# A change to a kernel

A Trainium2 kernel in raw Bass. Each change is traced through the code before it is run; then its result is given, and at the end why.

## The inputs

The reference program's inputs, by name, type and shape:

~~~text
dense_ctx: float32 [1024, 16]
ids: int32 [1024, 32]
tbl_0: float32 [12500, 16]
tbl_1: float32 [125000, 16]
tbl_2: float32 [12500, 16]
tbl_3: float32 [12500, 16]
tbl_4: float32 [1000, 16]
tbl_5: float32 [1250, 16]
tbl_6: float32 [1250, 16]
tbl_7: float32 [1250, 16]
tbl_8: float32 [125000, 16]
tbl_9: float32 [1250, 16]
tbl_10: float32 [1250, 16]
tbl_11: float32 [1250, 16]
tbl_12: float32 [1000, 16]
tbl_13: float32 [1000, 16]
tbl_14: float32 [12500, 16]
tbl_15: float32 [1000, 16]
tbl_16: float32 [1000, 16]
tbl_17: float32 [125000, 16]
tbl_18: float32 [1000, 16]
tbl_19: float32 [1000, 16]
tbl_20: float32 [12500, 16]
tbl_21: float32 [12500, 16]
tbl_22: float32 [1250, 16]
tbl_23: float32 [1250, 16]
tbl_24: float32 [1000, 16]
tbl_25: float32 [12500, 16]
tbl_26: float32 [125000, 16]
tbl_27: float32 [12500, 16]
tbl_28: float32 [12500, 16]
tbl_29: float32 [1000, 16]
tbl_30: float32 [1000, 16]
tbl_31: float32 [125000, 16]
W_top1: float32 [208, 512]
b_top1: float32 [512]
W_top2: float32 [512, 256]
b_top2: float32 [256]
W_top3: float32 [256, 1]
L0_rec_W0: float32 [32, 32, 64]
L0_rec_W1: float32 [32, 64, 64]
L0_rec_W2: float32 [32, 64, 64]
~~~

## The kernel

This version passes the check below.

~~~python
from contextlib import ExitStack
import concourse.bass as bass
from concourse import mybir
F32 = mybir.dt.float32
I32 = mybir.dt.int32
ALU = mybir.AluOpType
ACT = mybir.ActivationFunctionType
AX_X = mybir.AxisListType.X
P = 128
BATCH = 1024
FIELDS = 32
DIM = 16
HK = 64
LAYERS = 3
TILES = BATCH // P
PAIRS = 2 * TILES
D_CHUNK = 4
CHUNK = D_CHUNK * P
WIDE = 2 * CHUNK
ROWS = FIELDS * DIM
STEPS = FIELDS // 2
Q = P // FIELDS
SHIFT_TILES = 4
WRAP = Q * SHIFT_TILES
ROW_TILES = ROWS // P
POOL_STEPS = {(0, 1): (3, 7, 11, 15), (0, 2): (3, 7, 11), (1, 1): (3, 7, 11, 15), (1, 2): (3, 7, 11)}
POOL_STEPS_FIRST = {(0, 1): (), (0, 2): (), (1, 1): (7, 15), (1, 2): (5, 11)}
PHASES = tuple(POOL_STEPS)
DVE_RING, POOL_RING = 5, 2
GATHERS = {(0, 2): range(0, 4), (1, 1): range(4, 16), (1, 2): range(16, 20), (0, 1): range(20, FIELDS)}
GATHERED_AFTER = {(0, 1): (2, 2, 2, 6), (0, 2): (0, 0, 4), (1, 1): (2, 2, 2, 6), (1, 2): (1, 1, 2)}
L0_EARLY = {8: (0,), 10: (1,)}
L0_LATE = (2, 3)
BLOCK = 4
BLOCKS = STEPS // BLOCK
H1, H2 = 512, 256
HALF = 512
REST = HK + DIM
MLP_LOADS = 16 * 6
def pool_steps(it, h, layer):
    first = isinstance(it, int) and it == 0
    return (POOL_STEPS_FIRST if first else POOL_STEPS)[h, layer]
def dve_steps(it, h, layer):
    return tuple(t for t in range(STEPS) if t not in pool_steps(it, h, layer))
def in_tile(steps, it, h, layer):
    return sum(len(steps(it, *phase)) for phase in PHASES[:PHASES.index((h, layer))])
def made_before(steps, it, h, layer):
    whole = [sum(len(steps(i, *phase)) for phase in PHASES) for i in (0, 1)]
    if isinstance(it, int) and it == 0:
        return in_tile(steps, it, h, layer)
    return whole[1] * (it - 1) + (whole[0] + in_tile(steps, it, h, layer))
for _ring, _steps in ((DVE_RING, dve_steps), (POOL_RING, pool_steps)):
    assert all(sum(len(_steps(i, *phase)) for phase in PHASES) % _ring == 0 for i in (0, 1))
def cin_tower(nc, dense_ctx, ids, tables, w_top1, b_top1, w_top2, b_top2, w_top3,
              w0_ab, w0_ba, w0_diag, w1, w2, ident, out):
    with ExitStack() as ctx:
        def sb(name, shape, dt=F32):
            return ctx.enter_context(nc.sbuf_tensor(name, shape, dt))
        def psum(name, shape):
            return ctx.enter_context(nc.psum_tensor(name, shape, F32))
        def sem(name):
            return ctx.enter_context(nc.semaphore(name))
        x0_rows = nc.dram_tensor("x0_rows", (TILES * (FIELDS + WRAP), DIM * P), F32, kind="Internal").ap()
        x0_wide = sb("x0_wide", [P, 6, BLOCK * WIDE])
        dve_ring = sb("dve_ring", [P, DVE_RING, WIDE])
        pool_ring = sb("pool_ring", [P, POOL_RING, WIDE])
        l0_ring = sb("l0_ring", [P, SHIFT_TILES, WIDE])
        gathered = sb("gathered", [P, ROWS])
        x0_t = sb("x0_t", [P, ROW_TILES, P])
        x0_rot = sb("x0_rot", [P, WIDE])
        x0_shift = sb("x0_shift", [P, SHIFT_TILES, WIDE])
        squares = sb("squares", [FIELDS, WIDE])
        x_sb = [sb(f"x_sb{l}", [P, WIDE]) for l in range(2)]
        layer_out = sb("layer_out", [P, LAYERS, 2, CHUNK])
        z_half = sb("z_half", [P, P])
        z_low = sb("z_low", [HK, P])
        features = sb("features", [P, 2, BATCH])
        w0_sb = sb("w0_sb", [P, SHIFT_TILES, HK])
        w0d_sb = sb("w0d_sb", [FIELDS, HK])
        w_sb = [sb(f"w_sb{l}", [P, STEPS, HK]) for l in (1, 2)]
        ident_sb = sb("ident_sb", [P, P])
        idx = sb("idx", [P, FIELDS], I32)
        dense = sb("dense", [P, TILES, DIM])
        acc = [psum(f"acc{i}", [P, CHUNK]) for i in range(2)]
        x_ps = [psum(f"x_ps{l}", [P, WIDE]) for l in range(2)]
        x0_rot_ps = psum("x0_rot_ps", [P, WIDE])
        w0b_sb = pool_ring[:, 1, 0:SHIFT_TILES * HK].rearrange("p (t k) -> p t k", k=HK)
        free0 = x0_wide[:, 0:2, :].rearrange("p a n -> p (a n)")
        free1 = x0_wide[:, 2:4, :].rearrange("p a n -> p (a n)")
        taken = [0]
        def mlp(n, rows=P):
            taken[0] += n
            return free0[0:rows, taken[0] - n:taken[0]]
        wt1 = mlp(2 * H1).rearrange("p (c j) -> p c j", c=2)
        wt2 = mlp(H1 // P * H2).rearrange("p (c j) -> p c j", j=H2)
        wt3 = mlp(H2 // P)
        b1 = mlp(H1 // P)
        b2 = mlp(H2 // P)
        y_sb = mlp(BATCH, 1)
        h1 = free1[:, 0:H1 // P * BATCH].rearrange("p (c n) -> p c n", n=BATCH)
        h2 = free1[:, H1 // P * BATCH:(H1 + H2) // P * BATCH].rearrange("p (c n) -> p c n", n=BATCH)
        weights = sem("weights")
        weights_b = sem("weights_b")
        w0_added = sem("w0_added")
        idx_loaded = sem("idx_loaded")
        first_gathered = [sem(f"first_gathered{j}") for j in range(ROW_TILES)]
        rows_gathered = sem("rows_gathered")
        turned_made = sem("turned_made")
        x0_t_made = sem("x0_t_made")
        x0_staged = sem("x0_staged")
        rot_loaded = sem("rot_loaded")
        shift_loaded = sem("shift_loaded")
        rot_ps_made = sem("rot_ps_made")
        squares_made = sem("squares_made")
        x0_loaded = [sem(f"x0_loaded{i}") for i in range(6)]
        l0_made = sem("l0_made")
        l0_used = sem("l0_used")
        dve_made = sem("dve_made")
        dve_used = sem("dve_used")
        pool_made = sem("pool_made")
        pool_used = sem("pool_used")
        layer_done = [sem(f"layer_done{l}") for l in range(LAYERS)]
        x_ps_made = [sem(f"x_ps_made{l}") for l in range(2)]
        x_sb_made = [sem(f"x_sb_made{l}") for l in range(2)]
        layer_out_made = sem("layer_out_made")
        z_half_made = sem("z_half_made")
        z_low_made = sem("z_low_made")
        z_made = sem("z_made")
        dense_loaded = sem("dense_loaded")
        mlp_loaded = sem("mlp_loaded")
        dense_turned = sem("dense_turned")
        dense_made = sem("dense_made")
        mlp_done = sem("mlp_done")
        h1_made = sem("h1_made")
        h2_made = sem("h2_made")
        y_made = sem("y_made")
        y_written = sem("y_written")
        def out_count(layer, p):
            if layer == 0:
                return 1 if isinstance(p, int) and p == 0 else 3 * p
            if isinstance(p, int) and p == PAIRS - 1:
                return 3 * p + (2 if layer == 1 else 3)
            return 3 * p + (2 if layer == 1 else 4)
        def block_slot(h, block):
            return 2 * h + block if block < 2 else 2 + block
        def block_loads(it, h, block):
            return 32 * (it + 1) if block < 2 else 32 * (2 * it + h + 1)
        def staged(tile):
            first = 16 * (ROW_TILES + WRAP * DIM // P)
            return first + 32 * tile
        def rows_of(tile):
            return x0_rows[bass.ts(tile, FIELDS + WRAP), :]
        def turned(j):
            first = j % 2 * CHUNK + j // 2 * P
            return x0_rot_ps[:, first:first + P]
        def x0_step(h, t):
            return x0_wide[:, block_slot(h, t // BLOCK), (t % BLOCK) * WIDE:(t % BLOCK + 1) * WIDE]
        def iterations(eng, body):
            body(0)
            with eng.Fori(1, TILES - 2) as it:
                body(it)
            body(TILES - 2)
            body(TILES - 1)
        def there(it, ahead):
            return not isinstance(it, int) or it + ahead < TILES
        block = ctx.enter_context(nc.Block())
        @block.sync
        def _(sp):
            def load_idx(tile):
                sp.dma_start(idx[:], ids[bass.ts(tile, P), :]).then_inc(idx_loaded, 16)
            def stage(tile, parts):
                rows = rows_of(tile).rearrange("f (d b) -> (f d) b", b=P).rearrange("(j p) b -> p j b", p=P)
                for first, src in ((0, parts), (ROW_TILES, [j for j in parts if j < WRAP * DIM // P])):
                    if src:
                        dst = rows[:, first + src[0]:first + src[-1] + 1, :]
                        sp.dma_start(dst, x0_t[:, src[0]:src[-1] + 1, :]).then_inc(x0_staged, 16)
            def load_block(tile, h, blk):
                slot = block_slot(h, blk)
                rows = rows_of(tile)[2 * BLOCK * blk:2 * BLOCK * (blk + 1), h * WIDE:(h + 1) * WIDE]
                rows = rows.rearrange("(t a) n -> a t n", a=2)
                for a in range(2):
                    dst = x0_wide[a * HK:(a + 1) * HK, slot, :].rearrange("p (t n) -> p t n", n=WIDE)
                    src = rows[a].unsqueeze(0).broadcast_to([HK, BLOCK, WIDE])
                    sp.dma_start(dst, src).then_inc(x0_loaded[slot], 16)
            def load_rot(tile, h):
                for q in range(Q):
                    rows = rows_of(tile)[q:q + FIELDS, h * WIDE:(h + 1) * WIDE]
                    sp.dma_start(x0_rot[q * FIELDS:(q + 1) * FIELDS, :], rows).then_inc(rot_loaded, 16)
            def load_shift(tile, h):
                for q in range(Q):
                    rows = rows_of(tile)[Q:, h * WIDE:(h + 1) * WIDE]
                    row = rows.ap[0][0]
                    src = bass.AP(rows.tensor, rows.offset, [[row, FIELDS], [Q * row, SHIFT_TILES], list(rows.ap[1])])
                    sp.dma_start(x0_shift[q * FIELDS:(q + 1) * FIELDS, :, :], src).then_inc(shift_loaded, 16)
            def block_read(it, h, blk):
                def through(steps):
                    return made_before(steps, it, h, 2) + sum(t < BLOCK * (blk + 1) for t in steps(it, h, 2))
                sp.wait_ge(dve_made, through(dve_steps))
                sp.nop(nofuse=True)
                if not isinstance(it, int) or through(pool_steps) > 0:
                    sp.wait_ge(pool_made, through(pool_steps))
            load_idx(0)
            sp.dma_start(dense[:], dense_ctx.rearrange("(t p) f -> p t f", p=P)).then_inc(dense_loaded, 16)
            sp.dma_start(ident_sb[:], ident).then_inc(weights, 16)
            sp.dma_start(w0_sb[:], w0_ab).then_inc(weights, 16)
            sp.dma_start(w0d_sb[:], w0_diag).then_inc(weights, 16)
            sp.dma_start(w_sb[0][:], w1.rearrange("m h k -> (m h) k").rearrange("(t p) k -> p t k", p=P)).then_inc(weights, 16)
            sp.dma_start(w_sb[1][:], w2.rearrange("m h k -> (m h) k").rearrange("(t p) k -> p t k", p=P)).then_inc(weights, 16)
            sp.dma_start(w0b_sb[:], w0_ba).then_inc(weights_b, 16)
            for j in range(ROW_TILES):
                sp.wait_ge(x0_t_made, j + 1)
                stage(0, [j])
                sp.wait_ge(x0_staged, 16 * (j + 1 + min(j + 1, WRAP * DIM // P)))
                if j < ROW_TILES - 1:
                    load_block(0, 0, j)
            load_idx(1)
            load_rot(0, 0)
            load_shift(0, 0)
            load_block(0, 0, ROW_TILES - 1)
            sp.wait_ge(squares_made, 1)
            load_rot(0, 1)
            sp.wait_ge(l0_made, SHIFT_TILES)
            load_shift(0, 1)
            load_block(0, 1, 0)
            load_block(0, 1, 1)
            def body(it):
                for h in range(2):
                    p = 2 * it + h
                    if there(it, 1):
                        if h == 0:
                            sp.wait_ge(x0_t_made, ROW_TILES + it + 1)
                            stage(it + 1, list(range(ROW_TILES)))
                            if there(it, 2):
                                sp.wait_ge(rows_gathered, 16 * FIELDS * (it + 1))
                                load_idx(it + 2)
                            sp.wait_ge(x0_staged, staged(it + 1))
                            sp.nop(nofuse=True)
                        sp.wait_ge(squares_made, p + 2)
                        sp.nop(nofuse=True)
                        load_rot(it + 1, h)
                        sp.wait_ge(l0_made, SHIFT_TILES * (p + 2))
                        sp.nop(nofuse=True)
                        load_shift(it + 1, h)
                    if h == 0 or there(it, 1):
                        for blk in (2, 3):
                            block_read(it, h, blk)
                            load_block(it + h, 1 - h, blk)
                    if there(it, 1):
                        for blk in (0, 1):
                            block_read(it, h, blk)
                            load_block(it + 1, h, blk)
            iterations(sp, body)
            sp.dma_start(wt1[:, 0, :], w_top1[0:P, :]).then_inc(mlp_loaded, 16)
            sp.dma_start(wt1[0:REST, 1, :], w_top1[P:, :]).then_inc(mlp_loaded, 16)
            sp.dma_start(wt2, w_top2.rearrange("(c p) j -> p c j", p=P)).then_inc(mlp_loaded, 16)
            sp.dma_start(wt3, w_top3).then_inc(mlp_loaded, 16)
            sp.dma_start(b1, b_top1).then_inc(mlp_loaded, 16)
            sp.dma_start(b2, b_top2).then_inc(mlp_loaded, 16)
            sp.wait_ge(y_made, BATCH // HALF)
            sp.dma_start(out.rearrange("n a -> a n"), y_sb).then_inc(y_written, 16)
            sp.wait_ge(y_written, 16)
        @block.gpsimd
        def _(pool):
            def gather(fields, first=False):
                for f in fields:
                    pool.indirect_dma_start(
                        gathered[:, f * DIM:(f + 1) * DIM], None, tables[f],
                        bass.IndirectOffsetOnAxis(ap=idx[:, f:f + 1], axis=0)).then_inc(
                            first_gathered[f * DIM // P] if first else rows_gathered, 16)
            def phase(it, h, layer):
                p = 2 * it + h
                steps = pool_steps(it, h, layer)
                first = isinstance(it, int) and it == 0
                fields = list(GATHERS[h, layer])
                if not there(it, 1 if (h, layer) == (0, 1) else 2) or (first and (h, layer) == (0, 1)):
                    fields = []
                late = (h, layer) == (0, 2)
                for i, t in enumerate(steps):
                    n = made_before(pool_steps, it, h, layer) + i
                    if i == 0:
                        pool.wait_ge(x_sb_made[layer - 1], 4 * p + 4)
                    if layer == 1:
                        pool.wait_ge(x0_loaded[block_slot(h, t // BLOCK)], block_loads(it, h, t // BLOCK))
                    if not isinstance(n, int) or n >= POOL_RING:
                        pool.wait_ge(pool_used, n - POOL_RING + 1)
                    slot = (in_tile(pool_steps, it, h, layer) + i) % POOL_RING
                    nc.gpsimd.tensor_tensor(pool_ring[:, slot, :], x0_step(h, t), x_sb[layer - 1][:],
                                            ALU.mult).then_inc(pool_made, 1)
                    if not late and len(steps) == len(GATHERED_AFTER[h, layer]):
                        share = GATHERED_AFTER[h, layer][i]
                        gather(fields[:share])
                        fields = fields[share:]
                if fields and late:
                    pool.wait_ge(idx_loaded, 16 * (it + 3))
                    pool.wait_ge(turned_made, ROW_TILES * (it + 2))
                    pool.nop(nofuse=True)
                gather(fields)
            pool.wait_ge(idx_loaded, 16)
            gather(range(FIELDS), first=True)
            pool.wait_ge(idx_loaded, 32)
            pool.wait_ge(turned_made, ROW_TILES)
            gather(range(FIELDS))
            def body(it):
                for h, layer in PHASES:
                    phase(it, h, layer)
            iterations(pool, body)
        @block.scalar
        def _(act):
            def take_turned(tile):
                act.wait_ge(turned_made, ROW_TILES * (tile + 1))
                act.wait_ge(x0_staged, staged(tile - 1))
                rows = x0_rot_ps[:].rearrange("p (k s b) -> p s k b", k=2, b=P)[:, 0:ROW_TILES // 2]
                nc.scalar.copy(x0_t[:].rearrange("p (s k) b -> p s k b", k=2), rows).then_inc(x0_t_made, 1)
            def take_x0(p):
                act.wait_ge(rot_loaded, 16 * Q * (p + 1))
                if not isinstance(p, int) or p > 0:
                    act.wait_ge(l0_made, SHIFT_TILES * p)
                    act.wait_ge(layer_done[0], p)
                nc.scalar.copy(x0_rot_ps[:], x0_rot[:]).then_inc(rot_ps_made, 1)
                nc.scalar.activation(squares[:], x0_rot[0:FIELDS, :], ACT.Square).then_inc(squares_made, 1)
            def finish(layer, p, h, tile):
                a = acc[h]
                act.wait_ge(layer_done[layer], p + 1)
                if layer < 2:
                    for c in range(2):
                        for half in range(2):
                            nc.scalar.activation(x_ps[layer][half * HK:(half + 1) * HK, c * CHUNK:(c + 1) * CHUNK],
                                                 a[c * HK:(c + 1) * HK, :], ACT.Relu).then_inc(x_ps_made[layer], 1)
                if not isinstance(tile, int) or tile > 0:
                    act.wait_ge(z_half_made, LAYERS * (tile - 1) + (layer + 1))
                nc.scalar.activation(layer_out[:, layer, h, :], a[:], ACT.Relu).then_inc(layer_out_made, 1)
                if layer < 2:
                    act.wait_ge(layer_out_made, out_count(layer, p))
                    for c in range(2):
                        for half in range(2):
                            nc.scalar.copy(x_sb[layer][half * HK:(half + 1) * HK, c * CHUNK:(c + 1) * CHUNK],
                                           layer_out[c * HK:(c + 1) * HK, layer, h, :]).then_inc(x_sb_made[layer], 1)
            def lower(layer, tile):
                act.wait_ge(z_half_made, LAYERS * tile + (layer + 1))
                if not isinstance(tile, int) or tile + layer > 0:
                    act.wait_ge(z_made, LAYERS * tile + layer)
                nc.scalar.copy(z_low[:], z_half[HK:P, :]).then_inc(z_low_made, 1)
            act.wait_ge(dense_turned, 1)
            for c in range(2):
                nc.scalar.copy(features[HK:REST, 1, c * CHUNK:(c + 1) * CHUNK],
                               x0_rot_ps[0:DIM, c * CHUNK:(c + 1) * CHUNK]).then_inc(dense_made, 1)
            for j in range(ROW_TILES):
                act.wait_ge(turned_made, j + 1)
                nc.scalar.copy(x0_t[:, j, :], turned(j)).then_inc(x0_t_made, 1)
            take_x0(0)
            finish(0, 0, 0, 0)
            def body(it):
                for h in range(2):
                    p = 2 * it + h
                    if h == 0 or there(it, 1):
                        take_x0(p + 1)
                    finish(1, p, h, it)
                    if h == 1:
                        lower(0, it)
                    elif not (isinstance(it, int) and it == 0):
                        lower(2, it - 1)
                    if h == 0:
                        finish(0, p + 1, 1, it)
                        if there(it, 1):
                            take_turned(it + 1)
                    elif there(it, 1):
                        finish(0, p + 1, 0, it + 1)
                    if h == 1:
                        lower(1, it)
                    finish(2, p, h, it)
            iterations(act, body)
            lower(2, TILES - 1)
            done = 0
            for width, bias, dst, made in ((H1, b1, h1, h1_made), (H2, b2, h2, h2_made)):
                for n in range(BATCH // HALF):
                    for j in range(width // P):
                        bank = x_ps[done % 4 // 2][:, done % 2 * CHUNK:(done % 2 + 1) * CHUNK]
                        done += 1
                        act.wait_ge(mlp_done, done)
                        nc.scalar.activation(dst[:, j, n * HALF:(n + 1) * HALF], bank, ACT.Relu,
                                             bias=bias[:, j:j + 1]).then_inc(made, 1)
            for n in range(BATCH // HALF):
                done += 1
                act.wait_ge(mlp_done, done)
                nc.scalar.copy(y_sb[:, n * HALF:(n + 1) * HALF], acc[n][32 * n:32 * n + 1, :]).then_inc(y_made, 1)
        @block.vector
        def _(dve):
            def products(it, h, layer, between):
                p = 2 * it + h
                for i, t in enumerate(dve_steps(it, h, layer)):
                    n = made_before(dve_steps, it, h, layer) + i
                    if i == 0:
                        dve.wait_ge(x_ps_made[layer - 1], 4 * p + 4)
                    if layer == 1 and t % BLOCK == 0:
                        dve.wait_ge(x0_loaded[block_slot(h, t // BLOCK)], block_loads(it, h, t // BLOCK))
                    if not isinstance(n, int) or n >= DVE_RING:
                        dve.wait_ge(dve_used, n - DVE_RING + 1)
                    slot = (in_tile(dve_steps, it, h, layer) + i) % DVE_RING
                    nc.vector.tensor_tensor(dve_ring[:, slot, :], x0_step(h, t), x_ps[layer - 1][:],
                                            ALU.mult).then_inc(dve_made, 1)
                    if i + 1 in between:
                        between[i + 1]()
            def sum_over_d(layer, tile):
                dve.wait_ge(layer_out_made, out_count(layer, 2 * tile + 1))
                if not isinstance(tile, int) or tile + layer > 0:
                    dve.wait_ge(z_low_made, LAYERS * tile + layer)
                    dve.wait_ge(z_made, LAYERS * tile + layer)
                nc.vector.tensor_reduce(z_half[:],
                                        layer_out[:, layer].rearrange("p h (d b) -> p b (h d)", b=P),
                                        AX_X, ALU.add).then_inc(z_half_made, 1)
            def join_chunks(layer, tile):
                rows = slice(HK, P) if layer == 1 else slice(0, HK)
                dve.wait_ge(z_low_made, LAYERS * tile + (layer + 1))
                nc.vector.tensor_tensor(features[rows, layer // 2, bass.ts(tile, P)], z_half[0:HK, :],
                                        z_low[:], ALU.add).then_inc(z_made, 1)
            def l0_products(p, tiles):
                for t in tiles:
                    if t == 0:
                        dve.wait_ge(rot_ps_made, p + 1)
                        dve.wait_ge(shift_loaded, 16 * Q * (p + 1))
                    if not isinstance(p, int) or p > 0:
                        dve.wait_ge(l0_used, SHIFT_TILES * (p - 1) + (t + 1))
                    nc.vector.tensor_tensor(l0_ring[:, t, :], x0_shift[:, t, :], x0_rot_ps[:],
                                            ALU.mult).then_inc(l0_made, 1)
            dve.wait_ge(weights, 80)
            dve.wait_ge(weights_b, 16)
            nc.vector.tensor_tensor(w0_sb[:, 0:SHIFT_TILES - 1, :], w0_sb[:, 0:SHIFT_TILES - 1, :],
                                    w0b_sb[:, 0:SHIFT_TILES - 1, :], ALU.add).then_inc(w0_added, 1)
            for q in range(1, Q):
                rows = slice(q * FIELDS, (q + 1) * FIELDS)
                nc.vector.tensor_tensor(w0_sb[rows, SHIFT_TILES - 1, :], w0_sb[rows, SHIFT_TILES - 1, :],
                                        w0b_sb[rows, SHIFT_TILES - 1, :], ALU.add).then_inc(w0_added, 1)
            l0_products(0, range(SHIFT_TILES))
            def body(it):
                first = isinstance(it, int) and it == 0
                for h in range(2):
                    p = 2 * it + h
                    ahead = h == 0 or there(it, 1)
                    products(it, h, 1, {i: lambda tiles=tiles: l0_products(p + 1, tiles)
                                        for i, tiles in L0_EARLY.items()} if ahead else {})
                    if h == 1:
                        sum_over_d(0, it)
                    elif not first:
                        sum_over_d(2, it - 1)
                    if ahead:
                        l0_products(p + 1, L0_LATE)
                    if h == 1:
                        products(it, h, 2, {3: lambda: join_chunks(0, it), 6: lambda: sum_over_d(1, it),
                                            10: lambda: join_chunks(1, it)})
                    else:
                        products(it, h, 2, {} if first else {3: lambda: join_chunks(2, it - 1)})
            iterations(dve, body)
            sum_over_d(2, TILES - 1)
            join_chunks(2, TILES - 1)
        @block.tensor
        def _(pe):
            def turn(j):
                nc.tensor.transpose(turned(j), gathered[:, j * P:(j + 1) * P],
                                    ident_sb[:]).then_inc(turned_made, 1)
            def turn_tile(tile):
                pe.wait_ge(rows_gathered, 16 * FIELDS * tile)
                pe.wait_ge(l0_made, 2 * SHIFT_TILES * tile)
                for j in range(ROW_TILES):
                    turn(j)
            def layer0(p, h):
                if not isinstance(p, int) or p > 1:
                    pe.wait_ge(layer_out_made, 3 * p - 2)
                for t in range(SHIFT_TILES):
                    pe.wait_ge(l0_made, SHIFT_TILES * p + t + 1)
                    for c in range(2):
                        last = nc.tensor.matmul(acc[h][c * HK:(c + 1) * HK, :], w0_sb[:, t, :],
                                                l0_ring[:, t, c * CHUNK:(c + 1) * CHUNK], start=(t == 0), stop=False)
                    last.then_inc(l0_used, 1)
                pe.wait_ge(squares_made, p + 1)
                for c in range(2):
                    last = nc.tensor.matmul(acc[h][c * HK:(c + 1) * HK, :], w0d_sb[:],
                                            squares[:, c * CHUNK:(c + 1) * CHUNK], start=False, stop=True)
                last.then_inc(layer_done[0], 1)
            def contract(it, h, layer, between):
                p = 2 * it + h
                pe.wait_ge(layer_out_made, out_count(layer - 1, p))
                i_dve = i_pool = 0
                for t in range(STEPS):
                    if t in pool_steps(it, h, layer):
                        pe.wait_ge(pool_made, made_before(pool_steps, it, h, layer) + i_pool + 1)
                        tile = pool_ring[:, (in_tile(pool_steps, it, h, layer) + i_pool) % POOL_RING, :]
                        used = pool_used
                        i_pool += 1
                    else:
                        pe.wait_ge(dve_made, made_before(dve_steps, it, h, layer) + i_dve + 1)
                        tile = dve_ring[:, (in_tile(dve_steps, it, h, layer) + i_dve) % DVE_RING, :]
                        used = dve_used
                        i_dve += 1
                    for c in range(2):
                        last = nc.tensor.matmul(acc[h][c * HK:(c + 1) * HK, :], w_sb[layer - 1][:, t, :],
                                                tile[:, c * CHUNK:(c + 1) * CHUNK],
                                                start=(t == 0), stop=(t == STEPS - 1))
                    last.then_inc(used, 1)
                    if t == STEPS - 1:
                        n = (i_pool if used is pool_used else i_dve)
                        steps = pool_steps if used is pool_used else dve_steps
                        pe.wait_ge(used, made_before(steps, it, h, layer) + n)
                        pe.sem_inc(layer_done[layer], 1)
                    if t in between:
                        between[t]()
            pe.wait_ge(dense_loaded, 16)
            pe.wait_ge(weights, 80)
            for t in range(TILES):
                last = nc.tensor.matmul(x0_rot_ps[0:DIM, t * P:(t + 1) * P],
                                        dense[:, t, :], ident_sb[:], start=True, stop=True)
            last.then_inc(dense_turned, 1)
            pe.wait_ge(dense_made, 2)
            for j in range(ROW_TILES):
                pe.wait_ge(first_gathered[j], 16 * FIELDS // ROW_TILES)
                if j >= 2:
                    pe.wait_ge(x0_t_made, j - 1)
                turn(j)
            pe.wait_ge(w0_added, Q)
            layer0(0, 0)
            def body(it):
                for h in range(2):
                    p = 2 * it + h
                    ahead = h == 0 or there(it, 1)
                    contract(it, h, 1, {})
                    if ahead:
                        layer0(p + 1, 1 - h)
                    contract(it, h, 2, {3: lambda: turn_tile(it + 1)} if h == 0 and there(it, 1) else {})
            iterations(pe, body)
            pe.wait_ge(mlp_loaded, MLP_LOADS)
            done = 0
            for n in range(BATCH // HALF):
                cols = slice(n * HALF, (n + 1) * HALF)
                pe.wait_ge(z_made, LAYERS * HALF // P * (n + 1))
                for j in range(H1 // P):
                    out_cols = slice(j * P, (j + 1) * P)
                    bank = x_ps[done % 4 // 2][:, done % 2 * CHUNK:(done % 2 + 1) * CHUNK]
                    if done >= 4:
                        pe.wait_ge(h1_made, done - 3)
                    nc.tensor.matmul(bank, wt1[:, 0, out_cols], features[:, 0, cols], start=True, stop=False)
                    nc.tensor.matmul(bank, wt1[0:REST, 1, out_cols], features[0:REST, 1, cols],
                                     start=False, stop=True).then_inc(mlp_done, 1)
                    done += 1
            for n in range(BATCH // HALF):
                cols = slice(n * HALF, (n + 1) * HALF)
                pe.wait_ge(h1_made, H1 // P * (n + 1) if n else 8 - 4)
                for j in range(H2 // P):
                    bank = x_ps[done % 4 // 2][:, done % 2 * CHUNK:(done % 2 + 1) * CHUNK]
                    if done - 3 <= 8:
                        pe.wait_ge(h1_made, done - 3)
                    for c in range(H1 // P):
                        last = nc.tensor.matmul(bank, wt2[:, c, j * P:(j + 1) * P], h1[:, c, cols],
                                                start=(c == 0), stop=(c == H1 // P - 1))
                    last.then_inc(mlp_done, 1)
                    done += 1
            pe.wait_ge(h2_made, H2 // P * BATCH // HALF)
            for c in range(H2 // P):
                for n in range(BATCH // HALF):
                    last = nc.tensor.matmul(acc[n][32 * n:32 * n + 1, :], wt3[:, c:c + 1],
                                            h2[:, c, n * HALF:(n + 1) * HALF],
                                            start=(c == 0), stop=(c == H2 // P - 1))
                    if c == H2 // P - 1:
                        last.then_inc(mlp_done, 1)
def kernel(**inputs):
    import numpy as np
    import concourse.bacc as bacc
    from concourse.bass_utils import run_bass_kernel_spmd
    w0 = np.asarray(inputs["L0_rec_W0"])
    q, m, t = np.meshgrid(np.arange(Q), np.arange(FIELDS), np.arange(SHIFT_TILES), indexing="ij")
    a = ((m + q) % FIELDS).reshape(P, SHIFT_TILES)
    b = ((m + Q * (t + 1)) % FIELDS).reshape(P, SHIFT_TILES)
    arrays = {"w0_ab": w0[a, b], "w0_ba": w0[b, a], "w0_diag": w0[np.arange(FIELDS), np.arange(FIELDS)],
              "ident": np.eye(P, dtype=np.float32)}
    for name in ("b_top1", "b_top2", "W_top3"):
        arrays[name] = np.asarray(inputs[name]).reshape(-1, P).T
    for name in ["dense_ctx", "ids", "W_top1", "W_top2", "L0_rec_W1", "L0_rec_W2"] + \
            [f"tbl_{f}" for f in range(FIELDS)]:
        arrays[name] = np.asarray(inputs[name])
    nc = bacc.Bacc("TRN2", target_bir_lowering=False, num_devices=1)
    ap, feed = {}, {}
    for name, value in arrays.items():
        feed[f"in_{name}"] = np.ascontiguousarray(value)
        ap[name] = nc.dram_tensor(f"in_{name}", value.shape, mybir.dt.from_np(value.dtype), kind="ExternalInput").ap()
    out = nc.dram_tensor("out_y", (BATCH, 1), F32, kind="ExternalOutput").ap()
    cin_tower(nc, ap["dense_ctx"], ap["ids"], [ap[f"tbl_{f}"] for f in range(FIELDS)], ap["W_top1"], ap["b_top1"],
              ap["W_top2"], ap["b_top2"], ap["W_top3"], ap["w0_ab"], ap["w0_ba"], ap["w0_diag"],
              ap["L0_rec_W1"], ap["L0_rec_W2"], ap["ident"], out)
    result = run_bass_kernel_spmd(nc, [feed], core_ids=[0])
    return result.results[0]["out_y"]
~~~

## The check

Each version is built for the chip and then run in the instruction-level simulator with its race detector on. The run must end, and the outputs must be finite and agree with the reference within bounds. A version can fail by a data race, a semaphore race, a deadlock, NaN or inf, wrong values, a read of memory that it has not written, or a refusal by the build. The simulator fills memory that was never written with NaN and refuses most reads of bytes that still belong to an earlier tile.

## Change 1, to the kernel above

~~~diff
--- before.py
+++ after.py
@@ -32,7 +32,7 @@
 L0_EARLY = {8: (0,), 10: (1,)}
 L0_LATE = (2, 3)
 BLOCK = 4
-BLOCKS = STEPS // BLOCK
+FIRST_STEP = {1: 0, 2: 2 * BLOCK}
 H1, H2 = 512, 256
 HALF = 512
 REST = HK + DIM
@@ -153,7 +153,10 @@
         def turned(j):
             first = j % 2 * CHUNK + j // 2 * P
             return x0_rot_ps[:, first:first + P]
-        def x0_step(h, t):
+        def step_at(layer, t):
+            return (FIRST_STEP[layer] + t) % STEPS
+        def x0_step(h, layer, t):
+            t = step_at(layer, t)
             return x0_wide[:, block_slot(h, t // BLOCK), (t % BLOCK) * WIDE:(t % BLOCK + 1) * WIDE]
         def iterations(eng, body):
             body(0)
@@ -193,8 +196,9 @@
                     src = bass.AP(rows.tensor, rows.offset, [[row, FIELDS], [Q * row, SHIFT_TILES], list(rows.ap[1])])
                     sp.dma_start(x0_shift[q * FIELDS:(q + 1) * FIELDS, :, :], src).then_inc(shift_loaded, 16)
             def block_read(it, h, blk):
+                last = (BLOCK * blk - FIRST_STEP[2]) % STEPS + BLOCK
                 def through(steps):
-                    return made_before(steps, it, h, 2) + sum(t < BLOCK * (blk + 1) for t in steps(it, h, 2))
+                    return made_before(steps, it, h, 2) + sum(t < last for t in steps(it, h, 2))
                 sp.wait_ge(dve_made, through(dve_steps))
                 sp.nop(nofuse=True)
                 if not isinstance(it, int) or through(pool_steps) > 0:
@@ -226,10 +230,17 @@
             def body(it):
                 for h in range(2):
                     p = 2 * it + h
+                    if h == 0 or there(it, 1):
+                        block_read(it, h, 2)
+                        load_block(it + h, 1 - h, 2)
+                    if h == 0 and there(it, 1):
+                        sp.wait_ge(x0_t_made, ROW_TILES + it + 1)
+                        stage(it + 1, list(range(ROW_TILES)))
+                    if h == 0 or there(it, 1):
+                        block_read(it, h, 3)
+                        load_block(it + h, 1 - h, 3)
                     if there(it, 1):
                         if h == 0:
-                            sp.wait_ge(x0_t_made, ROW_TILES + it + 1)
-                            stage(it + 1, list(range(ROW_TILES)))
                             if there(it, 2):
                                 sp.wait_ge(rows_gathered, 16 * FIELDS * (it + 1))
                                 load_idx(it + 2)
@@ -241,11 +252,6 @@
                         sp.wait_ge(l0_made, SHIFT_TILES * (p + 2))
                         sp.nop(nofuse=True)
                         load_shift(it + 1, h)
-                    if h == 0 or there(it, 1):
-                        for blk in (2, 3):
-                            block_read(it, h, blk)
-                            load_block(it + h, 1 - h, blk)
-                    if there(it, 1):
                         for blk in (0, 1):
                             block_read(it, h, blk)
                             load_block(it + 1, h, blk)
@@ -284,7 +290,7 @@
                     if not isinstance(n, int) or n >= POOL_RING:
                         pool.wait_ge(pool_used, n - POOL_RING + 1)
                     slot = (in_tile(pool_steps, it, h, layer) + i) % POOL_RING
-                    nc.gpsimd.tensor_tensor(pool_ring[:, slot, :], x0_step(h, t), x_sb[layer - 1][:],
+                    nc.gpsimd.tensor_tensor(pool_ring[:, slot, :], x0_step(h, layer, t), x_sb[layer - 1][:],
                                             ALU.mult).then_inc(pool_made, 1)
                     if not late and len(steps) == len(GATHERED_AFTER[h, layer]):
                         share = GATHERED_AFTER[h, layer][i]
@@ -396,7 +402,7 @@
                     if not isinstance(n, int) or n >= DVE_RING:
                         dve.wait_ge(dve_used, n - DVE_RING + 1)
                     slot = (in_tile(dve_steps, it, h, layer) + i) % DVE_RING
-                    nc.vector.tensor_tensor(dve_ring[:, slot, :], x0_step(h, t), x_ps[layer - 1][:],
+                    nc.vector.tensor_tensor(dve_ring[:, slot, :], x0_step(h, layer, t), x_ps[layer - 1][:],
                                             ALU.mult).then_inc(dve_made, 1)
                     if i + 1 in between:
                         between[i + 1]()
@@ -492,7 +498,7 @@
                         used = dve_used
                         i_dve += 1
                     for c in range(2):
-                        last = nc.tensor.matmul(acc[h][c * HK:(c + 1) * HK, :], w_sb[layer - 1][:, t, :],
+                        last = nc.tensor.matmul(acc[h][c * HK:(c + 1) * HK, :], w_sb[layer - 1][:, step_at(layer, t), :],
                                                 tile[:, c * CHUNK:(c + 1) * CHUNK],
                                                 start=(t == 0), stop=(t == STEPS - 1))
                     last.then_inc(used, 1)
~~~

### Trace

1. The diff, hunk by hunk.
 - `BLOCKS` goes and `FIRST_STEP = {1: 0, 2: 2 * BLOCK}` arrives.
 - `step_at(layer, t)` rotates the step. `x0_step(h, layer, t)` indexes `x0_wide` slots through it.
 - `block_read` gets a rotated bound `last`, feeding the waits on `dve_made` and `pool_made`.
 - SP's `body` is reordered: blocks 2 and 3 are awaited and reloaded first, with `stage(it + 1)` between them. Then come the idx load, the `x0_staged` wait, rot, shift, and blocks 0 and 1.
 - The old loop over blocks 2, 3 after `load_shift` is removed.
 - The Pool and Vector products pass `layer`.
 - The matmul in `contract` indexes `w_sb[layer - 1][:, step_at(layer, t), :]`.

2. `BLOCKS`: no other printed line uses the name. `x0_step` has two callers and both now pass three arguments.

3. Do product and weight still match? For layer 2, t=0 gives step 8, t=7 gives 15, t=8 gives 0 and t=15 gives 7. The product reads x0 step 8 and the matmul reads weight column 8 for the same ring slot. Ring slots still follow unrotated t on all engines. `start=(t == 0)` and `stop=(t == STEPS - 1)` follow loop order, so each accumulation group still opens once. The sum holds the same sixteen terms.

4. `block_read` numbers. Block 2: (8-8)%16+4 = 4. Block 3: 8. Block 0: (0-8)%16+4 = 12. Block 1: 16. Layer 2 reads block 2 at t=0..3, block 3 at 4..7, block 0 at 8..11 and block 1 at 12..15. So each bound covers exactly its own block, on Vector and on Pool (t=3, 7, 11 map to steps 11, 15, 3). For tile 0, h=1, Pool has t=5 and 11, which are step 13 (block 3) and step 3 (block 0). The counts are then made_before 2, giving 2, 3, 4, 4 for blocks 2, 3, 0, 1. All agree.

5. Does layer 2 read a block before it is loaded? Layer 2 has no `x0_loaded` wait. Vector waits in layer 1 at t=0, 4, 8, 12, none of which is a Pool step, so all four blocks are present. Pool at tile 0 reads block 0 in layer 2 without its own wait, but first waits `x_sb_made[1]`. That follows `layer_done[1]`, which follows Vector's layer-1 products. Closed by `pool.wait_ge(x_sb_made[layer - 1], 4 * p + 4)`.

6. Can the new SP order deadlock? At it=0, h=0, SP waits for layer-2 products t<4 of p=0. Those need `x_ps_made[1]` and ring space, both served by Scalar and PE without SP. Next SP waits `x0_t_made` 5. It needs `turn_tile(1)`, run by PE after t=3, with `rows_gathered` 512 (issued up front at it=0) and `l0_made` 8. `l0_made` 8 needs `load_shift(0, 1)`, issued before the loop. `block_read(0, 0, 3)` needs t<8 and depends on nothing later in SP. `load_idx(2)` follows, and Pool waits for it only after all its own (0,2) steps.

7. At h=1, SP waits for p=2it+1 layer 2, t<8, before `load_rot(it + 1, 1)`. Are those products held up by that load? Layer 1 of h=1 needs `load_rot(it + 1, 0)` and `load_shift(it + 1, 0)`, issued in h=0. `squares_made` p+2 comes from `take_x0(p + 1)`, which needs only that h=0 rot load. The h=1 loads are consumed in body(it+1), so no cycle closes. A middle trip (it=3) has the same relations.

8. Staging order. At h=0 blocks 2, 3 load from tile it, staged earlier. At h=1 they load from tile it+1, after `sp.wait_ge(x0_staged, staged(it + 1))` in h=0. `stage` still adds 32 per tile to the initial 96, and Scalar's `staged(tile - 1)` wait precedes the `x0_t_made` that releases the next stage. This closes.

9. The last trip, it=7: `there(7, 1)` is false. At h=0 SP runs `block_read(7, 0, 2)`, a load, `block_read(7, 0, 3)`, a load. At h=1 nothing runs. Then comes `sp.dma_start(wt1[:, 0, :], w_top1[0:P, :])` with no wait between. Which bytes are these? `wt1` is `free0[0:P, 0:1024]`, that is `x0_wide` slot 0, columns 0..1023. `wt2` takes columns 1024..2047; `wt3`, `b1`, `b2` follow from 2048. Slot 0 holds h=0 block 0, where each step is 1024 columns: steps 0, 1 and 2.

10. Who still reads them? `products(7, 0, 2, ...)` on Vector reads steps 0, 1, 2 at t=8, 9, 10, all Vector steps since Pool has 3, 7, 11. SP's last wait is the block 3 one, `through(dve_steps)` with t<8: made_before plus 6 (t=0, 1, 2, 4, 5, 6). The Pool wait covers t=3 and 7. So the wait ends when the product of t=6 (and Pool's t=7) is done, with t=8, 9, 10 still to come.

11. Is there another order? The two block loads issued before are DMAs into slots 4 and 5 and give SP no wait. `mlp_loaded` is waited on only by PE and orders its reads after the load, not the load after Vector's reads. In the earlier order the block 3 bound was t<16, the whole of layer 2 for p=14, so that wait also covered slots 0 and 1. With the bound at 8, this cover is gone. The DMA page of the Trainium skill makes waits the issuing sequencer's business before dispatch; the DMA engines do not wait on semaphores. Nothing holds these writes back.

12. Other aliases: `h1` and `h2` lie in slots 2 and 3 and are written by Scalar after `mlp_done`. PE issues those matmuls only after both h=1 contractions of tile 7, whose `dve_made` and `pool_made` waits cover the readers. These hold.

13. Forecast: the MLP weight DMAs overwrite slot 0 with no order against Vector's reads at t=8, 9, 10 of tile 7, h=0, layer 2. The missing edge is absent on every schedule, so the race detector should report it; wrong values could follow but rank second.

Verdict before the run: it fails with a data race (chance of passing: 4 in 100).

### Result

The version failed with a data race.

~~~text
RaceCondition: Single-core race (core 0)
WRITE(x0_wide) without proper synchronization with prior op READ(x0_wide) which is DVE instruction #489, but this WRITE is only synchronized with DVE instructions through #488. The current op is SDMA packets on HWDGE queue of SP (qSPDynamicHW) engines 0,1,2,3,4,5,6,7,8,9,10,11,12,13,14,15 (#291 on engine 0).
Prior Instruction I-2207 : DVE TensorTensor wait:S[dve_used]>=374 out=[dt.float32@dve_ring_set+3072:[[5120, 128], [1, 1024]]] in=[dt.float32@x0_wide_set:[[24576, 128], [1, 1024]], dt.float32@x_ps1_set:[[1024, 128], [1, 1024]]] op=AluOpType.mult  update:S[dve_made]++1
Current Instruction I-489 :  SP DMACopy out=[dt.float32@x0_wide_set:[[24576, 128], [1, 512]]] in=[dt.float32@in_W_top1_set:[[512, 128], [1, 512]]] queue=qSPDynamicHW mode=Copy oob_is_err=True cce_op=AluOpType.bypass single_packet=False ant_dge_precooked=True  update:S[mlp_loaded]+=16
~~~

## Trying a fix

Steps 9 to 11 found it. DVE #489 is the t=8 product: n = 372 + 6 = 378, so dve_used>=374. SP's last wait, dve_made 378, reaches only #488. The W_top1 write, I-489, needs block 0's three Vector reads finished; the second W_top1 load and W_top2 share the gap.

~~~diff
--- before.py
+++ after.py
@@ -257,4 +257,5 @@
                             load_block(it + 1, h, blk)
             iterations(sp, body)
+            block_read(TILES - 1, 0, 0)
             sp.dma_start(wt1[:, 0, :], w_top1[0:P, :]).then_inc(mlp_loaded, 16)
             sp.dma_start(wt1[0:REST, 1, :], w_top1[P:, :]).then_inc(mlp_loaded, 16)
~~~

The added call makes SP wait for dve_made 381 and pool_made 95, past every slot 0 read at t=8 to 11 of tile 7, h=0. All six MLP loads and y_sb end at column 3080, inside that slot's 4096, so slot 1 needs no wait. Those products need nothing that SP issues later, so no deadlock arises. The remaining risk is a second fault hidden behind the first, in the reordered SP body; steps 6 to 8 make it small. Chance of passing: 93 in 100.

The patched version passed the check.

The passing run confirms, in the simulator (the patched version was not run on a chip), that the reported race is gone and that no further fault showed. The patch cures the fault and keeps the change; the MLP loads can no longer overlap the products up to t=11. Its `pool_made` wait orders slightly more than those loads need. "SP's last wait, dve_made 378" is inexact: `pool_made` at 94 follows it. "The W_top1 write, I-489, needs block 0's three Vector reads finished" is false: I-489 writes columns 0 to 511, which only the product at t=8 reads. The second `W_top1` load also meets only t=8, `W_top2` meets t=9, and the loads of `wt3`, `b1` and `b2`, which share the gap, meet t=10.

## Why change 1 failed

A DMA that reuses bytes of `x0_wide` must be ordered after their last reader, here by a wait on SP. The rule comes from the code and the message. Before the change the block 3 wait had the bound 16 and protected these lines. The Trainium skill's DMA page puts semaphore waits on the issuing sequencer before dispatch, so on a chip too the write may land before the read: harm, not run.

The trace in hindsight. The forecast was right. Steps 9 to 11 decided it: the aliasing of slot 0, the bound of 8 against readers at t=8, 9 and 10, and the lost bound of 16. The message names the pair of the first `W_top1` load and t=8; the pair of the second `W_top1` load and t=8, and the ones at t=9 and 10, against `wt2` and the `wt3`, `b1`, `b2` columns, follow from the code and are not printed. The patched version covers these too.

Step 7 has false words: `take_x0(p + 1)` "needs only that h=0 rot load". It also waits `l0_made` and `layer_done[0]`. Both come from work fed by earlier loads, so its finding of no cycle stands. The passing run settles the doubts about deadlock, matching weights and staging order for the simulator.

To carry over. When a wait's bound is tightened or waits are reordered in a loop, check the last trip and the code after the loop: a later write into aliased memory may have relied on the old, wider wait.
